# A change to a kernel

A Trainium2 kernel in raw Bass. Each change is traced through the code before it is run; then its result is given, and at the end why.

## The inputs

The reference program's inputs, by name, type and shape:

~~~text
x: float32 [4, 256, 256]
ctx_768: float32 [4, 4096, 192]
mask_BxS2_bf1: bool [4, 4096]
mask_BxS_bf1: bool [4, 256]
L0_xattn_Wq: float32 [256, 256]
L0_xattn_Wk: float32 [192, 256]
L0_xattn_Wv: float32 [192, 256]
L0_xattn_Wo: float32 [256, 256]
L0_attn_Wq: float32 [256, 512]
L0_attn_Wk: float32 [256, 512]
L0_attn_Wv: float32 [256, 512]
L0_attn_Wo: float32 [512, 256]
L0_ffn_gate_W: float32 [8, 256]
L0_ffn_gate_b: float32 [8]
L0_ffn_wi_W: float32 [1024, 256]
L0_ffn_wi_b: float32 [1024]
L0_ffn_wo_W: float32 [256, 1024]
L0_ffn_wo_b: float32 [256]
L0_ffn_lora_A: float32 [8, 4, 256]
L0_ffn_lora_B: float32 [8, 1024, 4]
L1_xattn_Wq: float32 [256, 128]
L1_xattn_Wk: float32 [192, 128]
L1_xattn_Wv: float32 [192, 256]
L1_xattn_W_film_in: float32 [256, 512]
L1_xattn_b_film_in: float32 [512]
L1_xattn_W_film_out: float32 [256, 512]
L1_xattn_b_film_out: float32 [512]
L1_xattn_g_norm_in: float32 [256]
L1_xattn_b_norm_in: float32 [256]
L1_xattn_g_norm_out: float32 [256]
L1_xattn_b_norm_out: float32 [256]
L1_xattn_g_ffn: float32 [256]
L1_xattn_b_ffn: float32 [256]
L1_xattn_W1: float32 [256, 1024]
L1_xattn_b1: float32 [1024]
L1_xattn_W2: float32 [1024, 256]
L1_xattn_b2: float32 [256]
L1_xattn_log_dt: float32 [256]
L1_xattn_A_re: float32 [256, 64]
L1_xattn_A_im: float32 [256, 64]
L1_xattn_C_re: float32 [256, 64]
L1_xattn_C_im: float32 [256, 64]
L1_xattn_D_skip: float32 [256]
L1_xattn_mod_gate: float32 []
L1_attn_Wq: float32 [256, 256]
L1_attn_bq: float32 [256]
L1_attn_Wk: float32 [256, 256]
L1_attn_bk: float32 [256]
L1_attn_Wv: float32 [256, 256]
L1_attn_bv: float32 [256]
L1_attn_Wp: float32 [256, 256]
L1_attn_bp: float32 [256]
L1_ffn_weight: float32 [256, 256]
L1_ffn_bias: float32 [256]
L1_ffn_delta_w: float32 [256, 8]
L1_ffn_delta_act: float32 [1]
~~~

## The kernel

This version passes the check below. Parts that the changes do not touch are left out, as marked.

~~~python
from contextlib import ExitStack, nullcontext
import numpy as np
import concourse.bass as bass
from concourse import mybir
F32 = mybir.dt.float32
BF16 = mybir.dt.bfloat16
I32 = mybir.dt.int32
U8 = mybir.dt.uint8
ALU = mybir.AluOpType
ACT = mybir.ActivationFunctionType
AX = mybir.AxisListType
NB, T, D, NK, CD = 4, 256, 256, 4096, 192
# ... lines 13 to 16 left out
INV2PI = 0.15915494309189535
# ... lines 18 to 20 left out
PI_IN = 3.1415925
# ... lines 22 to 25 left out
        self.sem, self.step, self.n, self.values, self.counted = sem, step, 0, {}, False
    def up(self, key=None):
        self.n += self.step
        if key is not None:
            assert not self.counted or self.values[key] == self.n, key
            self.values[key] = self.n
        return self.sem, self.step
    def at(self, key):
        return self.sem, self.values[key] if self.counted else 1
    def now(self):
        return self.sem, self.n
# ... lines 37 to 55 left out
    def at(self, key):
        return self.aps[self.where[key]]
# ... lines 58 to 68 left out
    at = [0] * n
# ... lines 70 to 78 left out
def mm(e, o, l, r, st, sp):
    return e.matmul(o, l, r, start=st, stop=sp, skip_group_check=True)
# ... lines 81 to 85 left out
def build(nc, dr, spec, out):
    ctx = ExitStack()
    with ctx:
        sigs = []
        held = {}
        def sig(name, step=1):
# ... lines 92 to 97 left out
        def sbt(c, name, shape, dt=F32):
            names[0] += 1
            return c.enter_context(nc.sbuf_tensor(f"{name}_{names[0]}", shape, dt))
        def pack(c, name, tile=None):
            n, items = spec[name]
# ... lines 103 to 118 left out
        R = [ctx.enter_context(nc.psum_tensor(f"R{i}", [128, 1024], F32)) for i in range(3)]
        B2 = [ctx.enter_context(nc.psum_tensor(f"B{i}", [128, 512], F32)) for i in range(2)]
# ... lines 121 to 157 left out
        def two(ap, a=2):
# ... lines 159 to 163 left out
        def stage_x0(c):
# ... lines 165 to 175 left out
            XN = sbt(c, "XN", [128, 2, 256])
# ... lines 177 to 184 left out
            XT = sbt(c, "XT", [128, 2, 256])
# ... lines 186 to 189 left out
            OT = sbt(c, "OT", [128, 4, 256])
# ... lines 191 to 196 left out
            ring, side = Slots(R[0:2]), Slots([R[2][:, 0:512], R[2][:, 512:1024], B2[0], B2[1]])
# ... lines 198 to 213 left out
            def chunk(b, part, i):
# ... lines 215 to 269 left out
            def tensor(e):
                def job(kind, b, *at):
# ... lines 272 to 354 left out
                    elif kind == "max":
                        g, buf, qs = at[0], at[0] % 2, QS[b % 2]
                        base, done = 33 * (4 * b + g), 34 * (4 * b + g)
# ... lines 358 to 455 left out
            def scalar(e):
# ... lines 457 to 482 left out
                for p, kt in pairs:
                    for k0 in (kt, kt + 1):
# ... lines 485 to 487 left out
                        e.activation(P[(32 * p + k0) % 3][:, :], ring.at(("s", p, k0))[:, :], ACT.Exp).then_inc(*EX.up((p, k0)))
# ... lines 489 to 493 left out
            def vector(e):
                def job(kind, b, *at):
# ... lines 496 to 501 left out
                    elif kind == "k":
# ... lines 503 to 512 left out
                        for i in range(2):
# ... lines 514 to 519 left out
                            e.tensor_tensor(rt[:, :], rt[:, :], KS[0][:, cs], ALU.subtract).then_inc(*KD.up(m))
# ... lines 521 to 540 left out
                    elif kind == "q" and at[0] == 2:
# ... lines 542 to 549 left out
                        e.tensor_tensor(QR[:, :, :], QR[:, :, :], QF[0][:, :, :], ALU.subtract).then_inc(*QC.up())
# ... lines 551 to 553 left out
                        e.tensor_tensor(QF[2][:, :, :], QR[:, :, :], QF[1][:, :, :], ALU.subtract).then_inc(*QC.up(("qf", b)))
# ... lines 555 to 577 left out
                    elif kind == "max":
                        g = at[0]
                        base = 33 * (4 * b + g)
# ... lines 581 to 590 left out
                        with e.If_ne(reg["dve"], 1):
                            for u in range(32):
                                e.wait_ge(s_gp, base + u + 1)
# ... lines 594 to 596 left out
                            e.wait_ge(s_gp, base + 33)
# ... lines 598 to 610 left out
                    elif kind == "tail":
                        g = at[0]
                        e.wait_ge(*TP.at((b, g)))
                        e.reciprocal(RC[:, :], side.at(("tail", b, g))[:, 0:256]).then_inc(*TC.up(("rc", b, g)))
# ... lines 615 to 631 left out
            def gpsimd(e):
                def job(kind, b, *at):
                    if kind == "k":
# ... lines 635 to 642 left out
                        for i in range(2):
# ... lines 644 to 648 left out
                            e.tensor_tensor(KS[2][:, cs], rt[:, :], KS[1][:, cs], ALU.subtract).then_inc(*KG.up(m))
# ... lines 650 to 654 left out
                    elif kind == "q" and at[0] == 3:
# ... lines 656 to 658 left out
                        for k in range(3):
                            e.dma_start(dr["x0_q"][b % 2, k].rearrange("(a p) t -> p a t", p=128), QF[k][:, :, :]).then_inc(*QSW.up(b if k == 2 else None))
                    elif kind == "q" and at[0] == 4:
# ... lines 662 to 664 left out
                        for s in range(6):
                            e.dma_start(QS[b % 2][16 * s:16 * s + 16, :, :],
                                        dr["x0_q"][b % 2, SLOT_Q[s]].rearrange("(h j) t -> j h t", j=16)).then_inc(*QSL.up(b if s == 5 else None))
# ... lines 668 to 687 left out
            def k_slots(e, b, g, hs, S, half=None):
# ... lines 689 to 694 left out
                e.wait_ge(*KG.at(8 * (2 * b + g // 2) + (3 if half == 0 else 7)))
# ... lines 696 to 700 left out
            def sync(e):
# ... lines 702 to 736 left out
                e.dma_start(tw[:, 0:nq], dr["pk_x0"][:, 0:nq]).then_inc(*LWK.up("k"))
# ... lines 738 to 740 left out
                e.dma_start(tw[:, nq:nv], dr["pk_x0"][:, nq:nv]).then_inc(*LWQ.up("q"))
                e.dma_start(tw[:, nv:], dr["pk_x0"][:, nv:]).then_inc(*LW.up("x0"))
# ... lines 743 to 760 left out
        def stage_hla(c):
# ... lines 762 to 769 left out
            ring, bank = Slots(R), Slots(B2)
# ... lines 771 to 778 left out
            def tensor(e):
# ... lines 780 to 801 left out
                for b, s in order:
                    XN, XT, QT, KT, KN, VN, A, Mq, Bm, WT, UT, UN, OT = (nb[nm, b % 2] for nm in (
                        "XN", "XT", "QT", "KT", "KN", "VN", "A", "Mq", "Bm", "WT", "UT", "UN", "OT"))
                    step, i = place(s)
                    ci = slice(0, 0) if i is None else slice(128 * i, 128 * i + 128)
# ... lines 807 to 848 left out
                    elif step == "c":
# ... lines 850 to 855 left out
                        heads(ps, KN[:, 0, ci], KN[:, 1, ci], A, True, True).then_inc(*M.up(("w", b, i)))
                    elif step == "d":
# ... lines 858 to 863 left out
                        heads(ps, VN[:, 0, ci], VN[:, 1, ci], Mq, True, True).then_inc(*M.up(("u", b, i)))
# ... lines 865 to 883 left out
            def scalar(e):
                for b, s in order:
                    XT, QT, WT, KN, VN, UT, UN, OT = (nb[nm, b % 2] for nm in ("XT", "QT", "WT", "KN", "VN", "UT", "UN", "OT"))
# ... lines 887 to 896 left out
                    elif step == "q":
                        e.wait_ge(*M.at(("q", b)))
                        acopy(e, QT[:, :, :], two(ring.at(("q", b))[:, :], 4)).then_inc(*S.up(("qt", b)))
                    elif step in ("kn", "vn"):
                        e.wait_ge(*M.at((step, b)))
                        acopy(e, (KN if step == "kn" else VN)[:, :, :], two(ring.at((step, b))[:, :])).then_inc(*S.up((step, b)))
# ... lines 903 to 905 left out
                    elif step == "d":
                        e.wait_ge(*M.at(("u", b, i)))
                        e.activation(UT[:, :], bank.at(("u", b, i))[:, 0:256], ACT.Copy, scale=-1.0).then_inc(*S.up(("u", b, i)))
# ... lines 909 to 911 left out
            def vector(e):
# ... lines 913 to 918 left out
                for b, s in order:
                    XN, KT, A, Mq, Bm = (nb[nm, b % 2] for nm in ("XN", "KT", "A", "Mq", "Bm"))
# ... lines 921 to 925 left out
                    elif step == "k":
                        e.wait_ge(*M.at(("k", b)))
                        e.tensor_copy(KT[:, :, :], two(ring.at(("k", b))[:, :], 4)).then_inc(*V.up(("kt", b)))
# ... lines 929 to 970 left out
        def stage_moe(c, x1a):
            t_moe, w = pack(c, "moe")
            XN = [sbt(c, f"XN{i}", [128, 2, 256]) for i in range(2)]
            XT = [sbt(c, f"XT{i}", [128, 2, 256]) for i in range(2)]
            LG = [sbt(c, f"LG{i}", [128, 2, 40]) for i in range(2)]
            MXX = [sbt(c, f"MXX{i}", [128, 2, 8]) for i in range(2)]
            LM = [sbt(c, f"LM{i}", [128, 2, 32]) for i in range(2)]
            LT = [sbt(c, f"LT{i}", [128, 256]) for i in range(2)]
            IT = [sbt(c, f"IT{i}", [128, 8, 256]) for i in range(2)]
# ... lines 980 to 993 stand in the diff
                for k, s in order:
                    if k < 2:
                        if s < 8:
                            out_.append(("moe", k, s))
                        if s >= 7:
                            out_.append(("moe", k + 2, s - 7))
                    elif k == 2:
                        out_ += [("s4d", *p) for p in s4_parts(s)]
                    elif s < 4:
# ... lines 1003 to 1039 stand in the diff
                        i = b % 2
                        if s == 1:
                            ps, free = bank.take(("xt", b), (S, ("xt", b)))
                            for sg, k in free:
                                e.wait_ge(*sg.at(k))
# ... lines 1045 to 1065 left out
                        elif s in (4, 5):
# ... lines 1067 to 1070 left out
                            for f in range(4):
                                fs = slice((f2 * 4 + f) * 128, (f2 * 4 + f) * 128 + 128)
                                o = ps[:, f * 256:f * 256 + 256]
                                mm(e, o, w["wi"][:, 0, fs], XT[i][:, 0, :], True, False)
                                mm(e, o, w["wi"][:, 1, fs], XT[i][:, 1, :], False, False)
                                if f == 0:
                                    e.wait_ge(*V.at(("lt", b)))
                                ins = mm(e, o, w["lb"][:, fs], LT[i][:, :], False, True)
# ... lines 1079 to 1086 left out
                                for ff in range(8):
                                    ins = mm(e, ps[:, k * 256:k * 256 + 256], IT[i][:, ff, k * 128:k * 128 + 128], w["wo"][:, ff, :], ff == 0, ff == 7)
                            ins.then_inc(*M.up(("out", b)))
            def scalar(e):
                for kind, *at in plan:
# ... lines 1092 to 1123 stand in the diff
                        if s == 1:
                            if b >= 2:
                                e.wait_ge(*V.at(("x", b - 2)))
                            e.wait_ge(*M.at(("xt", b)))
                            acopy(e, XT[i][:, :, :], two(bank.at(("xt", b))[:, :])).then_inc(*S.up(("xt", b)))
                        elif s in (4, 5):
                            f2 = s - 4
                            ps = ring.at(("in", b, f2))
                            for f in range(4):
                                ff = f2 * 4 + f
                                if f % 2 == 0:
                                    e.wait_ge(*M.at(("in", b, f2, f + 1)))
# ... lines 1136 to 1143 stand in the diff
                    e.scalar_tensor_tensor(rb, tb, -C1, x, ALU.mult, ALU.add).then_inc(*V4.up())
                    for cc in (C2, C3):
# ... lines 1146 to 1231 stand in the diff
                        xb, lg, mx, lm = xrows(b), LG[i], MXX[i], LM[i]
                        if s == 0:
                            norm_stats(e, i, xb, V, ("ve", b))
                            e.wait_ge(*NP.at(b))
                            norm_apply(e, i, xb, XN[i], V, ("xn", b))
                        elif s == 2:
# ... lines 1238 to 1245 left out
                            e.tensor_tensor(oh, oh, m1.broadcast_to([128, 2, 8]), ALU.is_equal).then_inc(*V.up())
# ... lines 1247 to 1251 left out
                            e.tensor_tensor(oh, oh, m1.broadcast_to([128, 2, 8]), ALU.is_equal).then_inc(*V.up())
                            e.wait_ge(*V.now())
                            for k in range(2):
                                ins = e.tensor_tensor(lm[:, k, :].rearrange("p (e r) -> p e r", r=4), lg[:, k, 8:40].rearrange("p (e r) -> p e r", r=4),
                                                      lg[:, k, 0:8].rearrange("p (e o) -> p e o", o=1).broadcast_to([128, 8, 4]), ALU.mult)
# ... lines 1257 to 1267 left out
            def gpsimd(e):
                for i in range(2):
                    ins = e.memset(LT[i][:, :], 0.0)
                ins.then_inc(*GZ.up("z"))
                for kind, *at in plan:
# ... lines 1273 to 1292 stand in the diff
                load(e, "s4d", t_s4, W4)
                for kind, *at in plan:
                    if kind == "keys":
                        keys["sync"](e, *at)
                    elif kind == "s4d" and at[0] == "store":
                        e.wait_ge(*V4.at(("kb", 3)))
                        for a in range(16):
                            e.dma_start(KL[16 * (a % 8):16 * (a % 8) + 16, a // 8, :], Kb[a:a + 1, :, :]).then_inc(*KLD.up("kl" if a == 15 else None))
            return dict(tensor=tensor, vector=vector, scalar=scalar, gpsimd=gpsimd, sync=sync, slots=(ring, bank))
        def stage_x1a(c, x1a):
            w = x1a[1]
            ring, bank = Slots(R[0:2]), Slots([B2[0], B2[1], R[2][:, 0:512], R[2][:, 512:1024]])
# ... lines 1305 to 1311 left out
            QT = [sbt(c, f"QT{i}", [128, 256]) for i in range(2)]
            MV = sbt(c, "MV", [128, 2 * NB, 2])
            RSD = sbt(c, "RSD", [128, 2 * NB])
            XN = sbt(c, "XN", [128, 2, 256])
            XT = two(AT[0][:, :, :].rearrange("p a b -> p (a b)"))
# ... lines 1317 to 1435 left out
            def scalar(e):
# ... lines 1437 to 1444 left out
                def weigh(p, h):
# ... lines 1446 to 1449 left out
                    e.activation(PM[i % 3][:, :], SC[p % 2][:, h, :], ACT.Exp, bias=SM[p % 3][:, h, NMAX:NMAX + 1], scale=RS).then_inc(*S.up(("e", p, h)))
                def copy(p, ch):
# ... lines 1452 to 1454 left out
                    acopy(e, SC[p % 2][:, :, ch * 512:ch * 512 + 512], two(ring.at(("s", p, ch))[:, :])).then_inc(*S.up(("sc", p, ch)))
# ... lines 1456 to 1464 left out
                def done(m):
# ... lines 1466 to 1468 left out
                    e.activation(CS[:, m, :], bank.at(("acc", m))[:, 0:192], ACT.Copy, scale=M1F[:, m:m + 1]).then_inc(*S.up(("cs", m)))
# ... lines 1470 to 1495 left out
            def vector(e):
# ... lines 1497 to 1522 left out
                    e.tensor_scalar(SM[p % 3][:, h, NMAX:NMAX + 1], t8[:, 0:1], -RS, None, ALU.mult).then_inc(*V.up(("nm", p, h)))
# ... lines 1524 to 1554 left out
                def add(p, h):
# ... lines 1556 to 1560 left out
                    e.reciprocal(rc, rc).then_inc(*V.up())
# ... lines 1562 to 1598 left out
            def gpsimd(e):
                e.memset(NG1[:, :], -1.0).then_inc(*GI.up())
                e.wait_ge(*QV.at("ve"))
                e.tensor_tensor(RSD[:, :], RSD[:, :], cst["nhalf"][:, 0:1].broadcast_to([128, 2 * NB]), ALU.pow).then_inc(*G.up("rs"))
# ... lines 1603 to 1623 left out
            def sync(e):
                def mask_in(b):
                    if b > 0:
                        e.wait_ge(*MRV.at(b - 1))
                    e.dma_start(MU[:, :], dr["m2"][b].rearrange("(a k) -> a k", k=128)).then_inc(*MUL.up(b))
# ... lines 1629 to 1640 left out
                e.dma_start(M1U[:, :], dr["m1"]).then_inc(*LM1.up("m1"))
# ... lines 1642 to 1659 left out
        def stage_x1b(c, late):
            w = dict(pack(c, "x1b", OV)[1])
            t_x1c, w2 = pack(c, "x1c")
            w.update(w2)
            ring, bank = Slots(R), Slots(B2)
# ... lines 1665 to 1673 left out
            re, im = slice(0, 2), slice(2, 4)
            def tensor(e):
# ... lines 1676 to 1682 left out
                for b, s in order:
                    i = b % 2
                    u, CT2, CTT, YF, HN, HT, IT = (nb[nm, i] for nm in ("u", "CT2", "CTT", "YF", "HN", "HT", "IT"))
                    if s == 0:
# ... lines 1687 to 1700 left out
                        ins.then_inc(*M.up(("c2", b)))
                    elif s in (2, 3):
# ... lines 1703 to 1706 left out
                        if s == 2:
                            e.wait_ge(*S.at(("c2", b)))
# ... lines 1709 to 1759 left out
            def scalar(e):
                for b, s in order:
                    i = b % 2
                    CT2, CTT, XF, HT, IT = (nb[nm, i] for nm in ("CT2", "CTT", "XF", "HT", "IT"))
                    if s == 0:
# ... lines 1765 to 1768 left out
                        e.wait_ge(*M.at(("c2", b)))
                        acopy(e, CT2, two(bank.at(("c2", b))[:, :])).then_inc(*S.up(("c2", b)))
                    elif s == 4:
                        e.wait_ge(*M.at(("xf", b)))
                        acopy(e, XF, two(ring.at(("xf", b))[:, :], 4)).then_inc(*S.up(("xf", b)))
# ... lines 1774 to 1785 left out
            def vector(e):
                def link(o, x, y, op, key=None):
                    e.wait_ge(*V.now())
                    e.tensor_tensor(o, x, y, op).then_inc(*V.up(key))
# ... lines 1790 to 1855 left out
            def gpsimd(e):
                for b, s in order:
# ... lines 1858 to 1863 left out
                    elif s in (2, 3):
                        nm, dst = (("fin", FI), ("fout", FO))[s - 2]
                        e.wait_ge(*V.at((nm, b)))
                        for h in range(2):
                            part = dst[:, :, 256 * h:256 * h + 256]
# ... lines 1869 to 1882 left out
        def stage_a1(c, views, wq):
# ... lines 1884 to 1906 left out
            WT = sbt(c, "q_WT", [128, 2, 256])
# ... lines 1908 to 1924 left out
            def tensor(e):
                def piece(b, p):
                    XN, XT = buf("XN", b), buf("XT", b)
# ... lines 1928 to 1951 left out
                def scores(u):
                    b, tl = u // 4, u % 4
                    QT, KT = buf("QT", b)[:, tl, :], buf("KT", b)[:, tl, :]
# ... lines 1955 to 1982 left out
                def weighted(u):
                    b, tl = u // 4, u % 4
                    VN, PT = buf("VN", b), buf("PT", u)
# ... lines 1986 to 2044 left out
            def scalar(e):
# ... lines 2046 to 2055 left out
                def exp(u, g):
# ... lines 2057 to 2072 left out
                for src, dst in (("da", EDA), ("dw", EDW)):
                    e.activation(dst[:, :], wq[src], ACT.Tanh, scale=4.0).then_inc(*QS.up())
                e.wait_ge(*QS.now())
                for src, dst in (("da", EDA), ("dw", EDW)):
                    e.activation(dst[:, :], dst[:, :], ACT.Exp, scale=0.5 * LN2).then_inc(*QS.up(src))
# ... lines 2078 to 2101 left out
            def vector(e):
# ... lines 2103 to 2129 left out
                def ts(o, x, s1, s2, o1, o2=None, key=None):
                    e.wait_ge(*QV.now())
                    ins = e.tensor_scalar(o, x, s1, s2, o1) if o2 is None else e.tensor_scalar(o, x, s1, s2, o1, o2)
                    ins.then_inc(*QV.up(key))
                def tt(o, x, y, op, key=None):
                    e.wait_ge(*QV.now())
                    e.tensor_tensor(o, x, y, op).then_inc(*QV.up(key))
                def bc(v, k):
                    return v[:, k, :].rearrange("p (n o) -> p n o", o=1).broadcast_to([128, 8, 32])
                def quantise(b, s):
                    i = 0 if b == "w" else b % 2
                    XN, AM, SCL, RCP, MK, CQ, PW = (qb[nm, i] for nm in ("XN", "AM", "SCL", "RCP", "MK", "CQ", "PW"))
# ... lines 2142 to 2149 left out
                    elif s == 1:
# ... lines 2151 to 2171 left out
                        e.reciprocal(RCP[:, :, :], SCL[:, :, :]).then_inc(*QV.up())
# ... lines 2173 to 2178 left out
                    elif s == 2:
# ... lines 2180 to 2183 left out
                        pi = PW[:, :, :].bitcast(I32)
# ... lines 2185 to 2201 left out
                for u in range(NU + 1):
# ... lines 2203 to 2208 left out
                    if u < NU:
# ... lines 2210 to 2220 left out
                        e.reciprocal(buf("SU", u)[:, :, :], buf("SU", u)[:, :, :]).then_inc(*V.up(("rc", u)))
                        e.wait_ge(*V.at(("rc", u)))
                        for k in range(2):
                            part = buf("PS", u)[:, :, parts[k]]
                            by = buf("SU", u)[:, k, :].rearrange("p (n o) -> p n o", o=1).broadcast_to(list(part.shape))
                            e.tensor_tensor(part, part, by, ALU.mult).then_inc(*V.up(("sc", u, k)))
# ... lines 2227 to 2239 left out
            def gpsimd(e):
# ... lines 2241 to 2251 left out
                def q_bias(b):
                    e.wait_ge(*QV.at(("y", b)))
                    e.tensor_tensor(xrows(b), xrows(b), row2(wq["bias"]), ALU.add).then_inc(*QN.up(("x", b)))
# ... lines 2255 to 2335 left out
def host_layout(I):
# ... lines 2337 to 2343 left out
    def bcast(v):
        return np.repeat(v.reshape(1, -1), 128, axis=0)
# ... lines 2346 to 2357 left out
    df = g[None, :] - np.arange(128)[:, None]
# ... lines 2359 to 2363 left out
    B16 = np.kron(np.eye(8, dtype=f), np.ones((16, 16), f))
    freq = 2 * np.pi * (g + 0.5) / 512.0
    Fm = np.concatenate([np.cos(np.outer(g, freq)), -np.sin(np.outer(g, freq))], axis=1).astype(f)
    Gm = (np.concatenate([np.cos(np.outer(freq, g)), -np.sin(np.outer(freq, g))], axis=0) * (4.0 / 512.0)).astype(f)
    inv = (np.float32(1.0) / np.float32(10000.0) ** (np.arange(8, dtype=f) * f(2.0) / f(16.0))).astype(f)
    ang = (np.arange(256, dtype=f)[:, None] * inv[None, :]).astype(f)
    cos, sin = np.cos(ang.astype(np.float64)).T, np.sin(ang.astype(np.float64)).T
    c16, s16 = np.repeat(cos, 2, axis=0), np.repeat(sin, 2, axis=0)
    s16[0::2] *= -1.0
    swap = np.arange(256) ^ 1
    cm = np.where(g[None, :128] <= g[:128, None], 0.0, -1e10).astype(f)
    packs = {}
    packs["const"] = dict(ident=np.eye(128, dtype=f), nhalf=np.full((128, 2), -0.5, f))
# ... lines 2377 to 2384 stand in the diff
                       Wo=rows(padrows(I["L0_xattn_Wo"]), 128), E17=E17, B16=B16)
    packs["hla"] = dict(Wq=rows(I["L0_attn_Wq"], 128), Wk=rows(I["L0_attn_Wk"], 128), Wv=rows(I["L0_attn_Wv"], 128),
                        Wo=rows(I["L0_attn_Wo"], 128), DA=np.concatenate([DA, DA[:, :128]], axis=1),
                        DM=np.concatenate([DM, DM[:, :128]], axis=1))
    la = I["L0_ffn_lora_A"].reshape(32, 256)
    lb = z(128, 1024)
    lb[:32] = I["L0_ffn_lora_B"].transpose(0, 2, 1).reshape(32, 1024)
    gb = z(40)
    gb[:8] = I["L0_ffn_gate_b"]
    packs["moe"] = dict(GA=rows(np.concatenate([I["L0_ffn_gate_W"], la], axis=0).T, 128), gb=bcast(gb),
                        pri=bcast(np.arange(8, 0, -1).astype(f)), wi=rows(I["L0_ffn_wi_W"].T, 128), lb=lb,
                        wib=I["L0_ffn_wi_b"].reshape(8, 128).T, wo=rows(I["L0_ffn_wo_W"].T, 128), wob=bcast(I["L0_ffn_wo_b"]))
    x1 = {k: I["L1_xattn_" + k] for k in ("Wq", "Wk", "Wv", "W_film_in", "b_film_in", "W_film_out", "b_film_out", "g_norm_in",
# ... lines 2398 to 2400 left out
    packs["x1b"] = dict(Wv=rows(x1["Wv"], 96), fin=rows(x1["W_film_in"], 128), finb=bcast(x1["b_film_in"]),
                        fout=rows(x1["W_film_out"], 128), foutb=bcast(x1["b_film_out"]), gi=bcast(x1["g_norm_in"]),
                        mg=bcast(x1["mod_gate"].reshape(1)), F=rows(Fm, 128), Gi=rows(Gm, 128))
    packs["x1c"] = dict(bi=bcast(x1["b_norm_in"]), go=bcast(x1["g_norm_out"]), bo=bcast(x1["b_norm_out"]), gf=bcast(x1["g_ffn"]),
                        bf=bcast(x1["b_ffn"]), Dsk=bcast(x1["D_skip"]), b2=bcast(x1["b2"]), b1=x1["b1"].reshape(8, 128).T,
# ... lines 2406 to 2409 left out
        return np.concatenate([w0.reshape(k, 16, 16), w1.reshape(k, 16, 16)], axis=2).reshape(k, 512)
# ... lines 2411 to 2422 left out
    for name, items in packs.items():
        off, views, cols = 0, {}, []
# ... lines 2425 to 2440 left out
def kernel(**inputs):
# ... lines 2442 to 2445 left out
    dr = {k: nc.dram_tensor("in_" + k, a.shape, mybir.dt.from_np(a.dtype), kind="ExternalInput").ap() for k, a in arrays.items()}
    dr["x0_q"] = nc.dram_tensor("x0_q", (2, 3, 256, 256), mybir.dt.bfloat16, kind="Internal").ap()
# ... lines 2448 to 2451 left out
~~~

## The check

Each version is built for the chip and then run in the instruction-level simulator with its race detector on. The run must end, and the outputs must be finite and agree with the reference within bounds. A version can fail by a data race, a semaphore race, a deadlock, NaN or inf, wrong values, a read of memory that it has not written, or a refusal by the build. The simulator fills memory that was never written with NaN and refuses most reads of bytes that still belong to an earlier tile. The race detector takes semaphore waits and drains, with what follows from them, as order. Queue order serves between TensorE's matmuls and transposes, except in the row-tile case below; on another engine it does not order a compute instruction's write after an earlier compute instruction's read, whatever the distance. It also counts as data races, when nothing orders them, two engines on one PSUM bank and 32-partition quadrant, reads included; two matmuls from different row tiles of one tiling mode into one bank and quadrant; and two Pool instructions in which different Q7 cores both read or both write the same 16 partitions, the cores being counted from each operand's start partition. A wait on an engine's compute instruction covers its earlier compute instructions. Most reads of SBUF or PSUM bytes last written under another tensor's name are refused, padding included.

## Change 1, to the kernel above

~~~diff
--- before.py
+++ after.py
@@ -980,14 +980,16 @@
             ring, bank = Slots(R), Slots(B2)
             keys = key_projection(c, x1a[1], bank)
             t_s4, ws = pack(c, "s4d")
-            zs = ["dt", "pr", "pi", "er", "co", "si", "t0", "t1", "nr", "ni", "cr", "ci", "den", "dr", "di", "w1", "w2"]
+            zs = ["dt", "pr", "pi", "den", "nden", "nr", "t0", "t1", "cr", "ci", "dr", "di", "b0"]
             Z = {k: sbt(c, "z_" + k, [128, 256]) for k in zs}
-            BFs = [{k: sbt(c, f"zb{i}_" + k, [128, 64, 16]) for k in ("x", "x2", "t", "r", "e", "co", "si", "V")} for i in range(2)]
+            PW = [{k: sbt(c, f"zp{h}_" + k, [128, 4, 256]) for k in ("x", "t", "r", "e", "co", "si")} for h in range(2)]
             Kb = sbt(c, "Kb", [16, 16, 256])
+            TAB = {k: sbt(c, "tab_" + k, [128, 256, 16]) for k in "vu"}
+            CMP = sbt(c, "cmp", [128, 128, 8])
             z = {k: v[:, :] for k, v in Z.items()}
             M, V, S, NP, GZ, LW = sig("moe_product"), sig("moe_vector"), sig("moe_inter"), sig("moe_root"), sig("moe_zero"), dsig("w_moe")
             W4, V4, S4, G4, M4 = dsig("w_s4d"), sig("s4d_vector"), sig("s4d_function"), sig("s4d_outer"), sig("s4d_kernel")
-            s4_steps = 4 + 5 + 6 + 1
+            s4_steps = 15
             order = woven([15, 15, s4_steps, 4], depth=4)
             def jobs():
                 out_ = []
@@ -1003,37 +1005,27 @@
                         out_ += [("keys", 0, 2 * s), ("keys", 0, 2 * s + 1)]
                 return out_
             def s4_parts(s):
-                if s < 3:
-                    return [("setup", s)]
-                if s == 3:
-                    return [("setup", 3), ("chunk", 0, 0)]
-                if s == 9:
-                    return [("chunk", 2, 0)]
-                if s == 15:
-                    return [("store", 0)]
-                c2, r = (0, s - 3) if s < 9 else (2, s - 9)
-                return [p for p in (("chunk", c2, r), ("chunk", c2 + 1, r - 1)) if 0 <= p[2] <= 4]
+                return ([("setup",)], [("angle", 0)], [("angle", 1)], [("base", 0), ("base", 1)], [("table", "v", 0, 0)], [("table", "v", 0, 1)],
+                        [("table", "u", 0, 0)], [("table", "u", 0, 1)], [("kernel", 0), ("kernel", 1), ("table", "v", 1, 0)],
+                        [("table", "v", 1, 1), ("moved", 0), ("moved", 1)], [("table", "u", 1, 0)], [("table", "u", 1, 1)],
+                        [("kernel", 2), ("kernel", 3)], [("moved", 2), ("moved", 3)], [("store",)])[s]
             plan = jobs()
-            def col(name, ch):
-                return Z[name][:, ch * 64:ch * 64 + 64].rearrange("p (d o) -> p d o", o=1).broadcast_to([128, 64, 16])
-            def row(name):
-                return ws[name].rearrange("p (o l) -> p o l", o=1).broadcast_to([128, 64, 16])
-            def flats(ch):
-                return {k: v[:, :, :].rearrange("p a b -> p (a b)") for k, v in BFs[ch % 2].items()}
+            def flats(h):
+                return {k: v[:, :, :].rearrange("p a b -> p (a b)") for k, v in PW[h].items()}
             def tensor(e):
                 for kind, *at in plan:
                     if kind == "keys":
                         if at[1] == 0:
                             e.wait_ge(*LA.at("x1a"))
                         keys["tensor"](e, *at)
-                    elif kind == "s4d" and at[0] == "chunk" and at[2] == 3:
+                    elif kind == "s4d" and at[0] == "kernel":
                         ch = at[1]
                         ps, free = ring.take(("s4", ch), (V4, ("kb", ch)))
                         for s, k in free:
                             e.wait_ge(*s.at(k))
-                        e.wait_ge(*V4.at(("r", ch)))
+                        e.wait_ge(*V4.at(("u", ch // 2, 1)))
                         for d in range(64):
-                            ins = mm(e, ps[0:16, d * 16:d * 16 + 16], BFs[ch % 2]["r"][:, d, :], BFs[ch % 2]["V"][:, d, :], True, True)
+                            ins = mm(e, ps[0:16, d * 16:d * 16 + 16], TAB["u"][:, ch * 64 + d, :], TAB["v"][:, ch * 64 + d, :], True, True)
                         ins.then_inc(*M4.up(ch))
                     elif kind == "moe":
                         b, s = at
@@ -1092,32 +1084,19 @@
                     if kind == "keys":
                         keys["scalar"](e, *at)
                     elif kind == "s4d" and at[0] == "setup":
-                        if at[1] == 0:
-                            e.wait_ge(*W4.at("s4d"))
-                            e.activation(z["dt"], ws["ldt"], ACT.Exp).then_inc(*S4.up("dt"))
-                            e.wait_ge(*V4.at("pr"))
-                            e.activation(z["er"], z["pr"], ACT.Exp).then_inc(*S4.up("er"))
-                            e.wait_ge(*V4.at("si"))
-                            e.activation(z["si"], z["t1"], ACT.Sin).then_inc(*S4.up("si"))
-                            e.wait_ge(*V4.at("co"))
-                            e.activation(z["co"], z["t0"], ACT.Sin, bias=ws["hpi"], scale=-1.0).then_inc(*S4.up("co"))
-                    elif kind == "s4d" and at[0] == "chunk":
-                        ch, part = at[1:]
-                        bf = flats(ch)
-                        if part == 1:
-                            if ch >= 2:
-                                e.wait_ge(*M4.at(ch - 2))
-                            e.wait_ge(*V4.at(("x", ch)))
-                            e.activation(bf["co"], bf["r"], ACT.Sin).then_inc(*S4.up(("sin", ch)))
-                            e.wait_ge(*G4.at(("x2", ch)))
-                            e.activation(bf["e"], bf["x2"], ACT.Exp).then_inc(*S4.up(("exp", ch)))
-                        elif part == 2:
-                            e.wait_ge(*V4.at(("si", ch)))
-                            e.activation(bf["si"], bf["r"], ACT.Sin).then_inc(*S4.up(("si", ch)))
-                            e.wait_ge(*V4.at(("co", ch)))
-                            e.activation(bf["co"], bf["t"], ACT.Sin, bias=ws["hpi"], scale=-1.0).then_inc(*S4.up(("co", ch)))
-                            e.wait_ge(*G4.at(("u2", ch)))
-                            e.activation(bf["e"], bf["x2"], ACT.Exp).then_inc(*S4.up(("ue", ch)))
+                        e.wait_ge(*W4.at("s4d"))
+                        e.activation(z["dt"], ws["ldt"], ACT.Exp).then_inc(*S4.up("dt"))
+                    elif kind == "s4d" and at[0] == "angle":
+                        h = at[1]
+                        p = flats(h)
+                        e.wait_ge(*V4.at("pr"))
+                        for k in range(4):
+                            ins = e.activation(PW[h]["e"][:, k, :], z["pr"], ACT.Exp, scale=float(2 ** (4 * h + k)))
+                        ins.then_inc(*S4.up(("e", h)))
+                        e.wait_ge(*V4.at(("si", h)))
+                        e.activation(p["si"], p["r"], ACT.Sin).then_inc(*S4.up(("si", h)))
+                        e.wait_ge(*V4.at(("co", h)))
+                        e.activation(p["co"], p["t"], ACT.Sin, bias=ws["hpi"], scale=-1.0).then_inc(*S4.up(("co", h)))
                     elif kind == "moe":
                         b, s = at
                         i = b % 2
@@ -1136,8 +1115,11 @@
                                 ins = e.activation(IT[i][:, ff, :], ps[:, f * 256:f * 256 + 256], ACT.Relu, bias=w["wib"][:, ff:ff + 1])
                             ins.then_inc(*S.up(("in", b, f2, 3)))
             def vector(e):
-                def reduced(x, tb, rb, add, off, key):
-                    e.tensor_scalar(tb, x, INV2PI, add, ALU.mult, ALU.add).then_inc(*V4.up())
+                def link(o, x, y, op, key=None):
+                    e.wait_ge(*V4.now())
+                    e.tensor_tensor(o, x, y, op).then_inc(*V4.up(key))
+                def reduced(x, tb, rb, key):
+                    e.tensor_scalar(tb, x, INV2PI, None, ALU.mult).then_inc(*V4.up())
                     e.wait_ge(*V4.now())
                     e.tensor_scalar(tb, tb, MAGIC, MAGIC, ALU.add, ALU.subtract).then_inc(*V4.up())
                     e.wait_ge(*V4.now())
@@ -1146,86 +1128,69 @@
                         e.wait_ge(*V4.now())
                         e.scalar_tensor_tensor(rb, tb, -cc, rb, ALU.mult, ALU.add).then_inc(*V4.up())
                     e.wait_ge(*V4.now())
-                    e.tensor_scalar(rb, rb, off, PI_IN, ALU.add, ALU.min).then_inc(*V4.up())
-                    e.wait_ge(*V4.now())
-                    e.tensor_scalar(rb, rb, -PI_IN, None, ALU.max).then_inc(*V4.up(key))
-                def cosine(tb, rb, key):
-                    e.wait_ge(*V4.now())
-                    e.tensor_scalar(tb, rb, -1.0, None, ALU.mult).then_inc(*V4.up())
-                    e.wait_ge(*V4.now())
-                    e.tensor_tensor(tb, tb, rb, ALU.max).then_inc(*V4.up(key))
-                def step(o, x, y, op, key=None):
-                    e.wait_ge(*V4.now())
-                    e.tensor_tensor(z[o], x, y, op).then_inc(*V4.up(key))
+                    e.tensor_scalar(rb, rb, PI_IN, -PI_IN, ALU.min, ALU.max).then_inc(*V4.up(key))
+                def table(nm, fh, part):
+                    h, fs = "vu".index(nm), slice(128 * fh, 128 * fh + 128)
+                    A, B = TAB[nm], CMP
+                    P1, P2 = (PW[i]["x"][:, :, :].rearrange("p a b -> p (a b)").rearrange("p (d m) -> p d m", m=8) for i in range(2))
+                    if part == 0:
+                        e.wait_ge(*V4.now())
+                        e.tensor_copy(B[:, :, 0], z["b0"][:, fs] if nm == "u" else ws["vb"].broadcast_to([128, 128])).then_inc(*V4.up())
+                        if nm == "v":
+                            e.tensor_copy(A[:, fs, 0], ws["va"].broadcast_to([128, 128])).then_inc(*V4.up())
+                    for k in range(3) if part == 0 else (3,):
+                        m = 2 ** k
+                        lo, hi = slice(0, m), slice(m, 2 * m)
+                        def power(k_):
+                            return PW[h][k_][:, k, fs].rearrange("p (d o) -> p d o", o=1).broadcast_to([128, 128, m])
+                        re, im = power("co"), power("si")
+                        e.wait_ge(*V4.now())
+                        e.tensor_tensor(A[:, fs, hi], A[:, fs, lo], re, ALU.mult).then_inc(*V4.up())
+                        e.tensor_tensor(P1[:, :, lo], B[:, :, lo], im, ALU.mult).then_inc(*V4.up())
+                        if k < 3:
+                            e.tensor_tensor(B[:, :, hi], B[:, :, lo], re, ALU.mult).then_inc(*V4.up())
+                            e.tensor_tensor(P2[:, :, lo], A[:, fs, lo], im, ALU.mult).then_inc(*V4.up())
+                        link(A[:, fs, hi], A[:, fs, hi], P1[:, :, lo], ALU.add, (nm, fh, 1) if k == 3 else None)
+                        if k < 3:
+                            e.tensor_tensor(B[:, :, hi], B[:, :, hi], P2[:, :, lo], ALU.subtract).then_inc(*V4.up())
                 for kind, *at in plan:
                     if kind == "s4d" and at[0] == "setup":
-                        if at[1] == 0:
-                            e.wait_ge(*W4.at("s4d"))
-                            e.wait_ge(*S4.at("dt"))
-                            e.tensor_tensor(z["pr"], z["dt"], ws["Are"], ALU.mult).then_inc(*V4.up("pr"))
-                            step("pi", z["dt"], ws["Aim"], ALU.mult)
-                            e.wait_ge(*V4.now())
-                            reduced(z["pi"], z["t0"], z["t1"], 0.0, 0.0, "si")
-                            cosine(z["t0"], z["t1"], "co")
-                        elif at[1] == 1:
-                            e.wait_ge(*S4.at("co"))
-                            step("nr", z["er"], z["co"], ALU.mult)
-                            e.wait_ge(*V4.now())
-                            e.tensor_scalar(z["nr"], z["nr"], -1.0, None, ALU.add).then_inc(*V4.up())
-                            step("ni", z["er"], z["si"], ALU.mult)
-                            step("t0", ws["Cre"], z["nr"], ALU.mult)
-                            step("t1", ws["Cim"], z["ni"], ALU.mult)
-                            step("cr", z["t0"], z["t1"], ALU.subtract)
-                            step("t0", ws["Cre"], z["ni"], ALU.mult)
-                            step("t1", ws["Cim"], z["nr"], ALU.mult)
-                            step("ci", z["t0"], z["t1"], ALU.add)
-                        elif at[1] == 2:
-                            step("t0", ws["Are"], ws["Are"], ALU.mult)
-                            step("t1", ws["Aim"], ws["Aim"], ALU.mult)
-                            step("den", z["t0"], z["t1"], ALU.add)
-                            e.wait_ge(*V4.now())
-                            e.reciprocal(z["den"], z["den"]).then_inc(*V4.up())
-                            step("t0", z["cr"], ws["Are"], ALU.mult)
-                            step("t1", z["ci"], ws["Aim"], ALU.mult)
-                            step("dr", z["t0"], z["t1"], ALU.add)
-                            step("t0", z["ci"], ws["Are"], ALU.mult)
-                            step("t1", z["cr"], ws["Aim"], ALU.mult)
-                            step("di", z["t0"], z["t1"], ALU.subtract)
-                            step("dr", z["dr"], z["den"], ALU.mult)
-                            step("di", z["di"], z["den"], ALU.mult)
-                        else:
-                            e.wait_ge(*V4.now())
-                            e.tensor_copy(Z["w1"][0:64, :], Z["dr"][0:64, :]).then_inc(*V4.up())
-                            e.tensor_scalar(Z["w1"][64:128, :], Z["di"][64:128, :], -1.0, None, ALU.mult).then_inc(*V4.up())
-                            e.tensor_scalar(Z["w2"][0:64, :], Z["di"][0:64, :], -1.0, None, ALU.mult).then_inc(*V4.up())
-                            e.tensor_scalar(Z["w2"][64:128, :], Z["dr"][64:128, :], -1.0, None, ALU.mult).then_inc(*V4.up("w2"))
-                    elif kind == "s4d" and at[0] == "chunk":
-                        ch, part = at[1:]
-                        BF, bf = BFs[ch % 2], flats(ch)
-                        if part == 1:
-                            e.wait_ge(*G4.at(("x", ch)))
-                            if ch >= 2:
-                                e.wait_ge(*M4.at(ch - 2))
-                            reduced(bf["x"], bf["t"], bf["r"], ws["q4"], ws["qpi"], ("x", ch))
-                        elif part == 2:
-                            e.wait_ge(*S4.at(("exp", ch)))
-                            e.tensor_tensor(bf["V"], bf["co"], bf["e"], ALU.mult).then_inc(*V4.up(("V", ch)))
-                            e.wait_ge(*G4.at(("u", ch)))
-                            e.wait_ge(*V4.now())
-                            reduced(bf["x"], bf["t"], bf["r"], 0.0, 0.0, ("si", ch))
-                            cosine(bf["t"], bf["r"], ("co", ch))
-                        elif part == 3:
-                            e.wait_ge(*S4.at(("co", ch)))
-                            e.tensor_tensor(BF["co"][:, :, :], BF["co"][:, :, :], col("w1", ch), ALU.mult).then_inc(*V4.up())
-                            e.tensor_tensor(BF["si"][:, :, :], BF["si"][:, :, :], col("w2", ch), ALU.mult).then_inc(*V4.up())
-                            e.wait_ge(*V4.now())
-                            e.tensor_tensor(bf["r"], bf["co"], bf["si"], ALU.add).then_inc(*V4.up())
-                            e.wait_ge(*V4.now())
-                            e.wait_ge(*S4.at(("ue", ch)))
-                            e.tensor_tensor(bf["r"], bf["r"], bf["e"], ALU.mult).then_inc(*V4.up(("r", ch)))
-                        elif part == 4:
-                            e.wait_ge(*M4.at(ch))
-                            e.tensor_copy(Kb[:, :, ch * 64:ch * 64 + 64], ring.at(("s4", ch))[0:16, :].rearrange("a (d b) -> a b d", b=16)).then_inc(*V4.up(("kb", ch)))
+                        e.wait_ge(*W4.at("s4d"))
+                        e.wait_ge(*S4.at("dt"))
+                        e.tensor_tensor(z["pi"], z["dt"], ws["Aim"], ALU.mult).then_inc(*V4.up("pi"))
+                        e.tensor_tensor(z["pr"], z["dt"], ws["Are"], ALU.mult).then_inc(*V4.up("pr"))
+                        e.tensor_tensor(z["t0"], ws["Are"], ws["Are"], ALU.mult).then_inc(*V4.up())
+                        e.tensor_tensor(z["t1"], ws["Aim"], ws["Aim"], ALU.mult).then_inc(*V4.up())
+                        link(z["den"], z["t0"], z["t1"], ALU.add)
+                        e.wait_ge(*V4.now())
+                        e.reciprocal(z["den"], z["den"]).then_inc(*V4.up())
+                        e.wait_ge(*V4.now())
+                        e.tensor_scalar(z["nden"], z["den"], -1.0, None, ALU.mult).then_inc(*V4.up("den"))
+                    elif kind == "s4d" and at[0] == "angle":
+                        h = at[1]
+                        p = flats(h)
+                        e.wait_ge(*G4.at(("x", h)))
+                        reduced(p["x"], p["t"], p["r"], ("si", h))
+                        e.wait_ge(*V4.now())
+                        e.scalar_tensor_tensor(p["t"], p["r"], -1.0, p["r"], ALU.mult, ALU.max).then_inc(*V4.up(("co", h)))
+                    elif kind == "s4d" and at[0] == "base":
+                        h = at[1]
+                        p = flats(h)
+                        e.wait_ge(*S4.at(("co", h)))
+                        e.tensor_tensor(p["co"], p["e"], p["co"], ALU.mult).then_inc(*V4.up())
+                        e.tensor_tensor(p["si"], p["e"], p["si"], ALU.mult).then_inc(*V4.up(("base", h)))
+                    elif kind == "s4d" and at[0] == "table":
+                        nm, fh, part = at[1:]
+                        if nm == "u" and fh == 0 and part == 0:
+                            e.wait_ge(*G4.at("d"))
+                            for o, x, y in ((TAB["u"][0:64, :, 0], z["dr"][0:64, :], z["den"][0:64, :]), (TAB["u"][64:128, :, 0], z["di"][64:128, :], z["nden"][64:128, :]),
+                                            (z["b0"][0:64, :], z["di"][0:64, :], z["nden"][0:64, :]), (z["b0"][64:128, :], z["dr"][64:128, :], z["nden"][64:128, :])):
+                                e.tensor_tensor(o, x, y, ALU.mult).then_inc(*V4.up())
+                        table(nm, fh, part)
+                    elif kind == "s4d" and at[0] == "moved":
+                        ch = at[1]
+                        e.wait_ge(*M4.at(ch))
+                        e.tensor_copy(Kb[:, :, ch * 64:ch * 64 + 64], ring.at(("s4", ch))[0:16, :].rearrange("a (d b) -> a b d", b=16)).then_inc(*V4.up(("kb", ch)))
                     elif kind == "moe":
                         b, s = at
                         i = b % 2
@@ -1273,20 +1238,34 @@
                     if kind == "moe" and at[1] == 0:
                         e.wait_ge(*V.at(("ve", at[0])))
                         norm_root(e, at[0] % 2).then_inc(*NP.up(at[0]))
-                    elif kind == "s4d" and at[0] == "chunk" and at[2] in (0, 1):
-                        ch, part = at[1:]
-                        BF, l = BFs[ch % 2], ("lv", "lu")[part]
-                        if part == 0:
-                            e.wait_ge(*V4.at("w2"))
-                            e.wait_ge(*W4.at("s4d"))
-                            if ch >= 2:
-                                e.wait_ge(*V4.at(("r", ch - 2)))
-                        else:
-                            e.wait_ge(*S4.at(("sin", ch)))
-                        e.tensor_tensor(BF["x"][:, :, :], col("pi", ch), row(l), ALU.mult).then_inc(*G4.up((("x", "u")[part], ch)))
-                        if part == 1:
-                            e.wait_ge(*S4.at(("exp", ch)))
-                        e.tensor_tensor(BF["x2"][:, :, :], col("pr", ch), row(l), ALU.mult).then_inc(*G4.up((("x2", "u2")[part], ch)))
+                    elif kind == "s4d" and at[0] == "setup":
+                        e.wait_ge(*W4.at("s4d"))
+                        e.wait_ge(*V4.at("pi"))
+                        for h in range(2):
+                            by = ws["lp"][:, 4 * h:4 * h + 4].rearrange("p (k o) -> p k o", o=1).broadcast_to([128, 4, 256])
+                            x = z["pi"].rearrange("p (o d) -> p o d", o=1).broadcast_to([128, 4, 256])
+                            e.tensor_tensor(PW[h]["x"][:, :, :], x, by, ALU.mult).then_inc(*G4.up(("x", h)))
+                    elif kind == "s4d" and at[0] == "base" and at[1] == 0:
+                        er, ei = PW[0]["co"][:, 0, :], PW[0]["si"][:, 0, :]
+                        e.wait_ge(*V4.at(("base", 0)))
+                        e.wait_ge(*V4.at("den"))
+                        e.tensor_scalar(z["nr"], er, -1.0, None, ALU.add).then_inc(*G4.up())
+                        e.tensor_tensor(z["t0"], ws["Cim"], ei, ALU.mult).then_inc(*G4.up())
+                        e.tensor_tensor(z["t1"], ws["Cre"], ei, ALU.mult).then_inc(*G4.up())
+                        e.wait_ge(*G4.now())
+                        e.tensor_tensor(z["cr"], ws["Cre"], z["nr"], ALU.mult).then_inc(*G4.up())
+                        e.tensor_tensor(z["ci"], ws["Cim"], z["nr"], ALU.mult).then_inc(*G4.up())
+                        e.wait_ge(*G4.now())
+                        e.tensor_tensor(z["cr"], z["cr"], z["t0"], ALU.subtract).then_inc(*G4.up())
+                        e.tensor_tensor(z["ci"], z["ci"], z["t1"], ALU.add).then_inc(*G4.up())
+                        e.wait_ge(*G4.now())
+                        e.tensor_tensor(z["t0"], z["cr"], ws["Are"], ALU.mult).then_inc(*G4.up())
+                        e.tensor_tensor(z["t1"], z["ci"], ws["Aim"], ALU.mult).then_inc(*G4.up())
+                        e.tensor_tensor(z["cr"], z["cr"], ws["Aim"], ALU.mult).then_inc(*G4.up())
+                        e.tensor_tensor(z["ci"], z["ci"], ws["Are"], ALU.mult).then_inc(*G4.up())
+                        e.wait_ge(*G4.now())
+                        e.tensor_tensor(z["dr"], z["t0"], z["t1"], ALU.add).then_inc(*G4.up())
+                        e.tensor_tensor(z["di"], z["ci"], z["cr"], ALU.subtract).then_inc(*G4.up("d"))
             def sync(e):
                 load(e, "x1a", x1a[0], LA)
                 load(e, "moe", t_moe, LW)
@@ -2377,8 +2356,8 @@
     dup = lambda a: np.concatenate([a.T, a.T], axis=0)
     half = np.concatenate([np.ones((64, 1), f), np.zeros((64, 1), f)])
     packs["s4d"] = dict(ldt=bcast(I["L1_xattn_log_dt"]), Are=dup(I["L1_xattn_A_re"]), Aim=dup(I["L1_xattn_A_im"]),
-                        Cre=dup(I["L1_xattn_C_re"]), Cim=dup(I["L1_xattn_C_im"]), q4=half * f(0.25), qpi=half * f(0.5 * np.pi),
-                        lv=bcast(np.arange(16, dtype=f)), lu=bcast(16 * np.arange(16, dtype=f)), hpi=np.full((128, 1), 0.5 * np.pi, f))
+                        Cre=dup(I["L1_xattn_C_re"]), Cim=dup(I["L1_xattn_C_im"]),
+                        lp=bcast(2.0 ** np.arange(8)), va=half, vb=1.0 - half, hpi=np.full((128, 1), 0.5 * np.pi, f))
     twice = lambda a: np.concatenate([a, a], axis=0)
     Wk0, Wv0 = I["L0_xattn_Wk"], I["L0_xattn_Wv"]
     packs["x0"] = dict(WkA=Wk0[0:128], WkB=twice(Wk0[128:192]), Wq=rows(I["L0_xattn_Wq"], 128), WvA=Wv0[0:128], WvB=twice(Wv0[128:192]),
~~~

### Trace

1. The diff, hunk by hunk.
   - Allocations: `Z` goes from 17 to 13 tiles of [128,256]. `BFs` is replaced by `PW` (2 x 6 x [128,4,256]), `TAB` (v and u, [128,256,16]) and `CMP` [128,128,8]. `s4_steps` becomes 15.
   - `s4_parts`: new kinds angle, base, table, kernel and moved.
   - TensorE: matmuls read `TAB` after `("u", ch // 2, 1)`.
   - ScalarE: one Exp for dt, four scaled Exps per half, two Sins per half.
   - VectorE: new `link`, a shorter `reduced`, `table`, and setup/angle/base/table/moved.
   - GpSimd: angle products in setup, then the coefficient arithmetic on nr, t0, t1, cr, ci, dr, di.
   - Host: `lp`, `va`, `vb` replace `q4`, `qpi`, `lv`, `lu`.

2. Space. Old: 17 + 64 = 81 KiB beside `Kb`. New: 13 + 48 + 32 + 4 = 97 KiB. Growth is 16 KiB per partition. The packs and the key projection buffers are partly left out, so the total cannot be formed.

3. Setup. VectorE waits for W4 and for S4 "dt", then writes pi, pr, t0, t1. `link` waits `V4.now()` before den = t0 + t1; the reciprocal and nden each wait as well. GpSimd waits for V4 "pi", reads pi and writes `PW[0]["x"]`, `PW[1]["x"]` as [128,4,256]. `lp` columns 0..3 hold 1,2,4,8 and 4..7 hold 16..128. Every byte has a writer before its reader.

4. Angles. For h=0 VectorE waits for G4 `("x", 0)`. The chain writes t, then r, with `V4.now()` between the printed steps. The joined min/max keeps r in [-PI_IN, PI_IN]. Then t = max(-r, r) after a wait, so the old reader of t has finished. ScalarE reads r after `("si", h)` and t after `("co", h)`. Does the Exp writing e meet an earlier reader? `PW[h]["e"]` is fresh for each h, so no.

5. Base. VectorE waits for S4 `("co", h)`, which covers e and si too. It writes co = e*co, then si = e*si. The second reads e and si only, so no pair here overlaps with a write.

6. Table, v, fh=0, part 0. Column 0 of `CMP` and of `TAB["v"]` is written, then `V4.now()`. At k=0, m=1: A[1] = A[0]*re, P1[0] = B[0]*im, B[1] = B[0]*re, P2[0] = A[0]*im; outputs and inputs are disjoint. `link` waits before A[1] += P1. B[1] -= P2 follows, and that same wait covers the P2 write. The next k waits again before rewriting P1 and P2. At k=2, columns 4..7 come from 0..3. At k=3 in part 1, A columns 8..15 come from 0..7 and B keeps its eight columns. P1 and P2 are the x tiles, 1024 = 128 x 8 floats, whose angle readers have been waited for. The reuse of `CMP` by the next table follows a `V4.now()`; the k=3 reader of B was covered by the last link.

7. Values. A - iB is multiplied by the power: A' = A re + B im and B' = B re - A im agree. For v, the first half starts (1,0) and gives cosine; the second starts (0,1) and gives sine. For u, the first half starts (dr,-di), the second (-di,-dr), matching the old w1 and w2. The signs through nden agree.

8. The new GpSimd coefficient block. It first waits for V4 `("base", 0)` and "den". The latter covers VectorE's reads of t0 and t1 before GpSimd overwrites them. nr, t0, t1 are written; wait; cr, ci; wait; cr -= t0, ci += t1; wait. Up to here each reuse is closed by `e.wait_ge(*G4.now())`.

9. The next four have no wait among them: `z["t0"] = z["cr"] * Are`, `z["t1"] = z["ci"] * Aim`, `z["cr"] = z["cr"] * Aim`, `z["ci"] = z["ci"] * Are`. Number them 1 to 4. Instruction 1 reads cr and instruction 3 writes it. Instruction 2 reads ci and instruction 4 writes it. Does anything order the write after the read? Each `.then_inc(*G4.up())` only increments; the next `G4.now()` wait comes after instruction 4. The waits before instruction 1 cover earlier work only. No other engine's wait stands between.

10. Could GpSimd order close it? The Trainium skill's GPSIMD reference says completion gates what waits on the semaphore and does not hold back the next Pool instruction. Each core does keep its own 16 partitions in order, and both operands start at partition 0, so the silicon value may well be right. The check's detector, however, takes only waits and drains as order off TensorE, and refuses a write after an earlier read whatever the distance. The whole [128,256] tile of cr overlaps, so this pair is unordered on every schedule; ci likewise.

11. Matmul side. The key `("u", 0, 1)` is set at k=3 of the u table and covers the earlier v table. Kernels 2 and 3 wait for `("u", 1, 1)`. The u table start waits for G4 "d", which covers dr and di. Each kernel fills ps[0:16, 0:1024] and moved reads it after `M4.at(ch)`.

12. Slots. Kernels 0 and 1 hold two of three ring slots until step 9's moved. Whether an interleaved MoE take before that needs `("kb", 0)` while VectorE waits on its product depends on left-out lines of `woven` and the MoE steps; it stays open. Base is at step 3, well before kernels at step 8.

13. Ranking. The GpSimd write-after-read on cr and ci is certain, is reached early, and needs no particular timing. The slot question is only possible and later. The forecast is a data race reported at the rewrite of `z["cr"]`, with `z["ci"]` right behind it.

Verdict before the run: it fails with a data race (chance of passing: 7 in 100).

### Result

The version passed the check. It also gave the right result on a Trainium2 chip.

## Why change 1 passed

A near version failed with a data race:

~~~text
RaceCondition: Serialization hazard (Pool instruction with Q7 core 4 writing SBUF partitions 64-79 then Pool instruction with Q7 core 0 writing SBUF partitions 64-79): the earlier instruction is Pool instruction #530 and engine Pool is only synchronized with Pool instructions through #528 when the current instruction issues; two Q7 cores both reading, or both writing, the same 16 SBUF partitions at the same time can corrupt data and hang the Pool engine (seen on trn2 hardware). Make the Pool engine wait for the earlier instruction's completion before it issues the current one.
Earlier instruction:
[cut]
~~~

From that version to this one (the hunks that bear on the fault; 2 others are left out):

~~~diff
--- before.py
+++ after.py
@@ -1137,4 +1137,6 @@
                         e.wait_ge(*V4.now())
                         e.tensor_copy(B[:, :, 0], z["b0"][:, fs] if nm == "u" else ws["vb"].broadcast_to([128, 128])).then_inc(*V4.up())
+                        if nm == "v":
+                            e.tensor_copy(A[:, fs, 0], ws["va"].broadcast_to([128, 128])).then_inc(*V4.up())
                     for k in range(3) if part == 0 else (3,):
                         m = 2 ** k
@@ -1180,6 +1182,9 @@
                     elif kind == "s4d" and at[0] == "table":
                         nm, fh, part = at[1:]
-                        if fh == 0 and part == 0:
-                            e.wait_ge(*G4.at("first " + nm))
+                        if nm == "u" and fh == 0 and part == 0:
+                            e.wait_ge(*G4.at("d"))
+                            for o, x, y in ((TAB["u"][0:64, :, 0], z["dr"][0:64, :], z["den"][0:64, :]), (TAB["u"][64:128, :, 0], z["di"][64:128, :], z["nden"][64:128, :]),
+                                            (z["b0"][0:64, :], z["di"][0:64, :], z["nden"][0:64, :]), (z["b0"][64:128, :], z["dr"][64:128, :], z["nden"][64:128, :])):
+                                e.tensor_tensor(o, x, y, ALU.mult).then_inc(*V4.up())
                         table(nm, fh, part)
                     elif kind == "s4d" and at[0] == "moved":
@@ -1242,7 +1247,4 @@
                             e.tensor_tensor(PW[h]["x"][:, :, :], x, by, ALU.mult).then_inc(*G4.up(("x", h)))
                     elif kind == "s4d" and at[0] == "base" and at[1] == 0:
-                        for o, v in ((TAB["v"][0:64, :, 0:1], 1.0), (TAB["v"][64:128, :, 0:1], 0.0)):
-                            ins = e.memset(o, v)
-                        ins.then_inc(*G4.up("first v"))
                         er, ei = PW[0]["co"][:, 0, :], PW[0]["si"][:, 0, :]
                         e.wait_ge(*V4.at(("base", 0)))
@@ -1264,10 +1266,5 @@
                         e.wait_ge(*G4.now())
                         e.tensor_tensor(z["dr"], z["t0"], z["t1"], ALU.add).then_inc(*G4.up())
-                        e.tensor_tensor(z["di"], z["ci"], z["cr"], ALU.subtract).then_inc(*G4.up())
-                        e.wait_ge(*G4.now())
-                        for o, x, y in ((TAB["u"][0:64, :, 0], z["dr"][0:64, :], z["den"][0:64, :]), (TAB["u"][64:128, :, 0], z["di"][64:128, :], z["nden"][64:128, :]),
-                                        (z["b0"][0:64, :], z["di"][0:64, :], z["nden"][0:64, :]), (z["b0"][64:128, :], z["dr"][64:128, :], z["nden"][64:128, :])):
-                            ins = e.tensor_tensor(o, x, y, ALU.mult)
-                        ins.then_inc(*G4.up("first u"))
+                        e.tensor_tensor(z["di"], z["ci"], z["cr"], ALU.subtract).then_inc(*G4.up("d"))
             def sync(e):
                 load(e, "x1a", x1a[0], LA)
~~~

The easiest break is in Pool: operands starting at different partitions give the same rows to different Q7 cores. The near version had `TAB["v"][64:128, :, 0:1]` in a Pool memset, where core 0 writes partitions 64-79. An earlier full-height Pool instruction has core 4 writing them. The memset pair came before any printed wait of its branch. The message names core 4, then core 0, with synchronization only through #528. Among the printed lines that differ, only this memset fits as the later instruction. The earlier one, #530, is a full-height Pool write that is not identified. The near version's `"first u"` loop does not fit: `e.wait_ge(*G4.now())` stands before it and covers every earlier Pool instruction, and its own half-height products all use cores 0 to 3, so none of them has core 4 writing.

Here VectorE does both jobs: `e.tensor_copy(A[:, fs, 0], ws["va"].broadcast_to([128, 128]))`, and the four half-height products after `e.wait_ge(*G4.at("d"))`. Every Pool operand printed in setup and base covers 128 partitions from 0, so each core keeps its own rows. `V4.now()` orders the new columns before the table reads them. The deciding rule comes from the message.

The unwaited rewrite of `z["cr"]` stays within each core's rows. The Trainium skill's GPSIMD reference has a core start the next instruction after finishing its share, which supports that order on the chip.

The trace in hindsight. Steps 9 and 10 went wrong. Steps 9 and 10 traced the pair correctly: `z["t0"]` reads `z["cr"]`, then `z["cr"]` is rewritten with no wait. Step 10 then called it "unordered on every schedule". It took the check's sentence on a write after an earlier read as certain to fire. The run accepted the pair; it does not show why.

What the printed code did show is that both operands start at partition 0 and span 128, so each Q7 core reads and rewrites only its own rows. Step 10 noted this and set it aside. Step 13's "certain" falls with the result.

No step compared start partitions across Pool instructions as a serialization risk, nor noted that the 64-row products run on VectorE. The space figures of step 2, 81 and 97 KiB, recount correctly. The slot question left open in step 12 led to no deadlock.

To carry over. When setup work is placed on Pool, list each operand's start partition: a half-height write from 64 after a full-height one needs a wait that covers the earlier instruction, or an explicit drain, between them. The in-place rewrite of `z["cr"]`, with the same start and span, stays within each core's rows, and was accepted here.
